# A change to a kernel

A Trainium2 kernel in Tile. Each change is traced through the code before it is run; then its result is given, and at the end why.

## The inputs

From the reference program:

~~~python
kernel_name = 'mk_cond_seq_d2_seqx_r4_2eda0f'
~~~

The reference program's inputs, by name, type and shape:

~~~text
x: float32 [128, 64, 256]
itok_B_0_2: int32 [128]
itok_B_0_15: int32 [128]
L0_cond_w1_nr: float32 [256, 256]
L0_cond_b1_nr: float32 [256]
L0_cond_w2_nr: float32 [256, 256]
L0_cond_b2_nr: float32 [256]
L0_cond_w1_tsr: float32 [256, 256]
L0_cond_b1_tsr: float32 [256]
L0_cond_w2_tsr: float32 [256, 256]
L0_cond_b2_tsr: float32 [256]
L0_cond_w1_sr: float32 [256, 512]
L0_cond_b1_sr: float32 [512]
L0_cond_w2_sr: float32 [512, 256]
L0_cond_b2_sr: float32 [256]
L0_cond_w3_sr: float32 [256, 256]
L0_cond_b3_sr: float32 [256]
L0_cond_gamma: float32 [256]
L0_cond_beta: float32 [256]
L1_cond_down_W: float32 [64, 256]
L1_cond_down_b: float32 [64]
L1_cond_up_W: float32 [256, 64]
L1_cond_up_b: float32 [256]
L1_cond_expert_W: float32 [16, 64, 64]
L1_cond_expert_b: float32 [16, 64]
L1_cond_domain_emb: float32 [16, 64]
L1_cond_ln_gamma: float32 [256]
L1_cond_ln_beta: float32 [256]
~~~

## The kernel

This version passes the check below.

~~~python
from contextlib import ExitStack
import numpy as np
import concourse.bass as bass
import concourse.bacc as bacc
import concourse.tile as tile
from concourse import mybir
from concourse.bass_utils import run_bass_kernel_spmd
F32 = mybir.dt.float32
F16 = mybir.dt.float16
I32 = mybir.dt.int32
U8 = mybir.dt.uint8
AF = mybir.ActivationFunctionType
ALU = mybir.AluOpType
AX = mybir.AxisListType
ET = mybir.EngineType
PSUM = bass.MemoryType.PSUM
P = 128
B, S, H, A, E = 128, 64, 256, 64, 16
SC = 64.0
EPS = 1e-5
NE = E + 2
LEAD = 5
NMAX = {"S": 32, "N": 34, "T": 32}
BASE = {"S": 0, "N": 32, "T": 66}
NT = 98
SLOTS = 4 * NT
FAR = 1000.0
BIG = 8192.0
YD = H + A
AHEAD = 3
LAST = 100
XBYTES = P * 2 * S * 4
UBYTES = P * 2 * H * 2
XMAX = (B - 1) * XBYTES
UMAX = (NE - 1) * UBYTES
class Pack:
    def __init__(self, **parts):
        self.at, n = {}, 0
        for k, a in parts.items():
            self.at[k] = (n, a.shape[1:])
            n += int(np.prod(a.shape[1:]))
        self.array = np.ascontiguousarray(
            np.concatenate([a.reshape(a.shape[0], -1) for a in parts.values()], axis=1)
        )
    def view(self, t, k):
        n, shape = self.at[k]
        v = t[:, n : n + int(np.prod(shape))]
        if len(shape) == 2:
            v = v.rearrange("p (a b) -> p a b", a=shape[0])
        return v
def layout(x, itok_B_0_2, itok_B_0_15, **w):
    f = lambda a: np.ascontiguousarray(np.asarray(a))
    w = {k.replace("L0_cond_", "").replace("L1_cond_", ""): f(v) for k, v in w.items()}
    two = lambda a: f(a.reshape(-1, P, a.shape[1]).transpose(1, 0, 2))
    col = lambda a: f(a.reshape(-1, P).T)
    rep = lambda a, n=P: f(np.broadcast_to(a.reshape(1, -1), (n, a.size)))
    r = np.arange(P, dtype=np.float32)
    packs = {
        "ids": Pack(cls=f(itok_B_0_2).reshape(B, 1), dom=f(itok_B_0_15).reshape(B, 1)),
        "pc": Pack(tri=(r[:, None] < r[None, :]).astype(np.float32), bid=r[:, None],
                   ident=np.eye(P, dtype=np.float32)),
        "pd": Pack(dwT=two(w["down_W"].T), gamc=col(w["gamma"]), betc=col(w["beta"]),
                   dwb=np.tile(w["down_b"], 2).reshape(P, 1), b1s=col(w["b1_sr"]), b2s=col(w["b2_sr"]),
                   b1n=col(w["b1_nr"]), b1t=col(w["b1_tsr"]), bos=col(w["b3_sr"]), bon=col(w["b2_nr"]),
                   bot=col(w["b2_tsr"])),
        "w1s": Pack(w=two(w["w1_sr"])),
        "wos": Pack(wo=two(w["w3_sr"]), woT=two(w["w3_sr"].T)),
        "w2s": Pack(w=two(w["w2_sr"])),
        "wn": Pack(w1=two(w["w1_nr"]), wo=two(w["w2_nr"]), woT=two(w["w2_nr"].T)),
        "wt": Pack(w1=two(w["w1_tsr"]), wo=two(w["w2_tsr"]), woT=two(w["w2_tsr"].T)),
        "rows": Pack(gam=rep(w["gamma"], 1), lng=rep(w["ln_gamma"], 1), lnb=rep(w["ln_beta"], 1)),
        "brow": Pack(n=rep(w["b2_nr"], 1), t=rep(w["b2_tsr"], 1), upb=rep(w["up_b"], 1), beta=rep(w["beta"], 1)),
        "ex": Pack(w=f(np.concatenate([w["expert_W"]] * 2, axis=1).transpose(1, 0, 2))),
        "eb": Pack(b=f(w["expert_b"].T), emb=f(w["domain_emb"].T)),
        "upT": Pack(w=f(np.concatenate([w["up_W"].T, w["up_W"].T], axis=0))),
    }
    arrays = {"xT": f(f(x).reshape(B, S, 2, P).transpose(0, 3, 2, 1)).reshape(B, P, 2 * S)}
    arrays.update({k: p.array for k, p in packs.items()})
    return arrays, packs
class Builder:
    def __init__(self, tc, nc, d, packs, out):
        self.tc, self.nc, self.d, self.packs, self.out = tc, nc, d, packs, out
    def sb(self, name, shape, dt=F32):
        return self.sp.tile(shape, dt, name=name)
    def load(self, name, eng=None, dt=F32, rows=None):
        src = self.d[name]
        n = rows or src.shape[0]
        t = self.sb("i_" + name, [n, src.shape[1]], dt)
        (eng or self.nc.sync).dma_start(t, src.to_broadcast([n, src.shape[1]]) if rows else src)
        pack = self.packs[name]
        return {k: pack.view(t, k) for k in pack.at}
    def build(self):
        tc = self.tc
        with ExitStack() as es:
            es.enter_context(tc.manual_schedule())
            self.sp = es.enter_context(tc.tile_pool(name="sp", bufs=1))
            self.pp = es.enter_context(tc.tile_pool(name="pp", bufs=1, space=PSUM))
            self.y = [self.pp.tile([P, 2, 512], F32, name=f"y{i}") for i in range(2)]
            self.hid = [self.pp.tile([P, 512], F32, name=f"hid{i}") for i in range(2)]
            self.pdTb = self.pp.tile([P, 4, P], F32, name="pdT")
            self.pdT = self.pdTb[:, 0]
            self.pup = self.pp.tile([P, 2, H], F32, name="pup")
            dp = es.enter_context(tc.tile_pool(name="dp", bufs=1, space=bass.MemoryType.DRAM))
            self.utd = dp.tile([NE, P, 2 * H], F16, name="utd")
            self.buffers()
            self.prologue()
            self.cascade()
    def buffers(self):
        t2 = lambda n, s, dt=F32: [self.sb(f"{n}{i}", s, dt) for i in range(2)]
        self.xr = [self.sb(f"xr{i}", [P, 4, 2 * S]) for i in range(AHEAD + 1)]
        self.xfirst = {(c, p): self.sb(f"xf{c}{p}", [P, 4, 2 * S]) for c in "NT" for p in range(AHEAD)}
        self.xh1, self.xl1 = t2("xh", [P, 2, 258], F16), t2("xl", [P, 2, 258], F16)
        self.xh, self.xl = ([t[:, :, 0:256] for t in ts] for ts in (self.xh1, self.xl1))
        self.g, self.gh, self.gl = t2("g", [P, 2, 256]), t2("gh", [P, 2, 256], F16), t2("gl", [P, 2, 256], F16)
        self.s1g = self.sb("s1g", [P, 4, 256])
        self.s1h, self.s1l = self.sb("s1h", [P, 4, 256], F16), self.sb("s1l", [P, 4, 256], F16)
        self.st = t2("st", [P, 12])
        self.v, self.rs, self.nm1 = t2("v", [P, 4]), t2("rs", [P, 4]), t2("nm1", [P, 2])
        self.ds = t2("ds", [P, 2, A])
        self.zt = t2("zt", [P, 2, H])
        self.hg, self.t1, self.t2 = t2("hg", [P, P]), t2("t1", [P, 2, P], F16), t2("t2", [P, 2, P], F16)
        self.u = t2("u", [P, 4, 2 * H], F16)
        self.y2, self.o = t2("y2", [P, 2, H]), t2("o", [P, 2, H])
        self.idx = {c: self.sb("idx" + c, [P, LEAD], I32) for c in "SNT"}
        self.lu = {c: self.sb("lu" + c, [1, 4], I32) for c in "SNT"}
        self.lf = self.sb("lf", [P, 1], F16)
    def split(self, src, hi, lo, scale=SC, dve=False):
        nc = self.nc
        if dve:
            nc.vector.tensor_scalar(hi, src, scale, None, ALU.mult)
        else:
            nc.scalar.activation(hi, src, AF.Copy, scale=scale)
        nc.vector.scalar_tensor_tensor(lo, src, scale, hi, ALU.mult, ALU.subtract)
    def split_pool(self, src, wide, hi, lo):
        nc = self.nc
        nc.scalar.activation(wide, src, AF.Copy, scale=SC)
        nc.scalar.activation(hi, src, AF.Copy, scale=SC)
        nc.gpsimd.tensor_tensor(lo, wide, hi, ALU.subtract)
    def prologue(self):
        nc, sb = self.nc, self.sb
        V = nc.vector
        ids = self.load("ids", dt=I32)
        pc = self.load("pc", eng=nc.scalar)
        exw = self.load("ex")["w"]
        upT = self.upT = self.load("upT", eng=nc.scalar)["w"]
        pd = self.pd = self.load("pd", eng=nc.scalar)
        w1s = self.load("w1s", eng=nc.scalar)["w"]
        w2s = self.load("w2s", eng=nc.scalar)["w"]
        self.ident, self.bid, self.tri = pc["ident"], pc["bid"], pc["tri"]
        rowS = sb("rowS", [P, 128])
        nc.gpsimd.iota(rowS, [[1, 128]], base=-int(FAR), channel_multiplier=0, allow_small_or_imprecise_dtypes=True)
        self.mhalf = sb("mhalf", [P, 4])
        nc.gpsimd.memset(self.mhalf, -0.5)
        warm = sb("warm", [P, 4])
        nc.scalar.activation(warm, self.mhalf, AF.Gelu)
        self.ut = sb("ut", [P, NE, 2 * H], F16)
        nc.gpsimd.memset(self.ut[A:P, :, H : 2 * H], 0.0)
        row = sb("row", [P, SLOTS])
        nc.gpsimd.iota(row, [[1, SLOTS]], base=0, channel_multiplier=0, allow_small_or_imprecise_dtypes=True)
        ones = sb("ones", [P, P])
        nc.gpsimd.memset(ones, 1.0)
        avg = sb("avg", [P, P])
        nc.gpsimd.memset(avg, 1.0 / H)
        base = sb("base", [P, 4])
        nc.gpsimd.memset(base[:, 0:1], 0.0)
        nc.gpsimd.memset(base[:, 1:2], 4.0 * BASE["N"])
        nc.gpsimd.memset(base[:, 2:3], 4.0 * BASE["T"])
        for i in range(2):
            nc.gpsimd.memset(self.t1[i][A:P], 1.0)
        self.W = {}
        for c in "NT":
            self.W[c + "b"] = sb("bias" + c, [P, YD], F16)
            nc.gpsimd.memset(self.W[c + "b"], 0.0)
        self.one16 = sb("one16", [P, P], F16)
        nc.gpsimd.memset(self.one16, 1.0)
        m = sb("m", [P, 4])
        V.tensor_scalar(m[:, 0:1], ids["cls"], 2, None, ALU.is_equal)
        bid16 = sb("bid16", [P, 1], F16)
        V.tensor_copy(bid16, self.bid)
        pr, pr2 = self.hid
        nc.tensor.matmul(pr[:, 0:1], self.tri, m[:, 0:1], start=True, stop=True)
        dS = sb("dS", [P, 1])
        V.scalar_tensor_tensor(dS, m[:, 0:1], -FAR, pr[:, 0:1], ALU.mult, ALU.add)
        oh = sb("oh", [P, SLOTS], F16)
        V.tensor_scalar(oh[:, 0:128], rowS, dS, None, ALU.is_equal)
        nc.tensor.matmul(pr2[0:1, 0:128], bid16, oh[:, 0:128], start=True, stop=True)
        self.tx = sb("tx", [1, 128], I32)
        V.tensor_scalar(self.tx, pr2[0:1, 0:128], float(XBYTES), None, ALU.mult)
        for p in range(AHEAD):
            self.fetch_x("S", p, self.values(self.tx[:, 4 * p : 4 * p + 4], XMAX))
            if p == 0:
                self.late_wos = self.load("wos")
        self.eb = self.load("eb")
        self.brow = self.load("brow", rows=33)
        rk, ms = sb("rk", [P, 8]), sb("ms", [P, 1])
        ti, ti2 = sb("ti", [P, 4], I32), sb("ti2", [P, 4], I32)
        tf = self.tf = sb("tf", [P, 4])
        cnt = sb("cnt", [P, 3])
        cnti = self.cnti = sb("cnti", [P, 6], I32)
        dest, ev = sb("dest", [P, 1]), sb("ev", [P, 4])
        ev16 = sb("ev16", [P, 1], F16)
        dg = sb("dg", [P, 2, A])
        dgc = self.dgc = sb("dgc", [P, 2, A])
        pdt = self.pdT
        b32 = sb("b32", [P, P], F16)
        self.idh, self.idl = sb("idh", [P, 2, P + A], F16), sb("idl", [P, 2, A], F16)
        def ranks():
            nc.tensor.matmul(pr[:, 0:4], self.tri, m, start=True, stop=True)
            nc.tensor.matmul(pr[:, 4:8], ones, m, start=True, stop=True)
        def average():
            for k in range(2):
                nc.tensor.matmul(pdt[:, 0:A], avg, dg[:, k], start=(k == 0), stop=(k == 1))
        ts, tt = V.tensor_scalar, V.tensor_tensor
        steps = [
            lambda: ts(m[:, 1:2], ids["cls"], 0, None, ALU.is_equal),
            lambda: ts(m[:, 2:3], ids["cls"], 1, None, ALU.is_equal),
            lambda: ts(ev[:, 0:1], ids["dom"], -1.0, float(E), ALU.max, ALU.min),
            lambda: V.tensor_reduce(ms, m[:, 0:3], AX.X, ALU.add),
            lambda: ts(ev[:, 1:2], ev[:, 0:1], -1.0, E + 1.0, ALU.is_equal, ALU.mult),
            lambda: ts(m[:, 3:4], ms, -1.0, 1.0, ALU.mult, ALU.add),
            ranks,
            lambda: ts(ev[:, 2:3], ev[:, 0:1], float(E), None, ALU.is_equal),
            lambda: ts(b32, self.bid.to_broadcast([P, P]), 32.0, -BIG, ALU.mult, ALU.add),
            lambda: tt(ev[:, 3:4], ev[:, 1:2], ev[:, 2:3], ALU.add),
            lambda: V.tensor_copy(rk, pr[:, 0:8]),
            lambda: tt(ev16, ev[:, 3:4], ev[:, 0:1], ALU.add),
            lambda: ts(ti, rk[:, 4:8], 3.0, None, ALU.add),
            lambda: tt(base[:, 0:3], base[:, 0:3], rk[:, 0:3], ALU.add),
            lambda: ts(ti2, ti, 2, None, ALU.arith_shift_right),
        ]
        steps2 = [
            lambda: V.tensor_copy(tf, ti2),
            lambda: ts(dg[:, 0], pd["dwT"][:, 0], pd["gamc"][:, 0:1], None, ALU.mult),
            lambda: ts(base[:, 3:4], tf[:, 1:2], 4.0, 4.0 * BASE["N"], ALU.mult, ALU.add),
            lambda: (ts(dg[:, 1], pd["dwT"][:, 1], pd["gamc"][:, 1:2], None, ALU.mult), average()),
            lambda: tt(base[:, 3:4], base[:, 3:4], rk[:, 3:4], ALU.add),
            lambda: V.tensor_copy(cnt, tf[:, 0:3]),
            lambda: tt(base, base, m, ALU.mult),
            lambda: tt(cnt[:, 1:2], tf[:, 1:2], tf[:, 3:4], ALU.add),
            lambda: V.tensor_reduce(dest, base, AX.X, ALU.add),
            lambda: ts(cnti[:, 0:3], cnt, float(LEAD), None, ALU.max),
            lambda: ts(oh, row, dest, None, ALU.is_equal),
            lambda: ts(cnti[:, 3:6], cnti[:, 0:3], 1, None, ALU.bitwise_and),
        ]
        for f in steps:
            f()
        ew = self.ew = sb("ew", [P, E, A], F16)
        nc.scalar.activation(ew, exw, AF.Copy, scale=SC)
        V.scalar_tensor_tensor(ew[A:P], exw[A:P], SC, ew[A:P], ALU.mult, ALU.subtract)
        self.uh, self.ul = sb("uh", [P, H], F16), sb("ul", [P, H], F16)
        self.split(upT, self.uh, self.ul)
        w1h, w1l = sb("w1sh", [P, 2, 2 * H], F16), sb("w1sl", [P, 2, 2 * H], F16)
        for k in range(2):
            self.split(w1s[:, k], w1h[:, k], w1l[:, k])
        self.W["S1"] = (w1h, w1l)
        self.b1 = sb("b1", [P, 4])
        bh, bl = self.xh1[0][:, :, 256], self.xl1[0][:, :, 256]
        V.tensor_copy(bh, pd["bos"])
        tt(bl, pd["bos"], bh, ALU.subtract)
        w2h, w2l = sb("w2sh", [P, 4, H], F16), sb("w2sl", [P, 4, H], F16)
        wide = sb("wide", [P, 4, H])
        self.expert_products(range(0, 3))
        for i in range(2):
            sl = slice(2 * i, 2 * i + 2)
            self.split_pool(w2s[:, sl], wide[:, sl], w2h[:, sl], w2l[:, sl])
            if i == 0:
                self.xsplit("S", 0)
        self.W["S2"] = (w2h, w2l)
        for f in steps2:
            f()
        nc.gpsimd.tensor_scalar(self.idh[:, 0, 0:P], self.ident, SC, None, ALU.mult)
        nc.gpsimd.tensor_scalar(self.idh[:, 1, A : A + P], self.ident, SC, None, ALU.mult)
        self.expert_splits(0)
        for k in range(2):
            tt(dgc[:, k], dg[:, k], pdt[:, 0:A], ALU.subtract)
        self.dest_ready = (row, oh, ev16, b32, bid16)
        self.expert_splits(1)
    def tables(self):
        nc, sb, V = self.nc, self.sb, self.nc.vector
        row, oh, ev16, b32, bid16 = self.dest_ready
        p1, p2 = self.pup.rearrange("p a b -> p (a b)"), self.pdTb.rearrange("p a b -> p (a b)")[:, 0:SLOTS]
        nc.tensor.matmul(p2[0:1], bid16, oh, start=True, stop=True)
        nc.tensor.matmul(p1[0:1, 0:SLOTS], ev16, oh, start=True, stop=True)
        self.tab = sb("tab", [1, NT + 1, 8], I32)
        nc.gpsimd.memset(self.tab[:, NT - AHEAD :, 0:4], 0)
        nc.gpsimd.memset(self.tab[:, 0, 4:8], 0)
        for o, ps, bytes_ in (
            (self.tab[:, 0 : NT - AHEAD, 0:4], p2[0:1, 4 * AHEAD :], XBYTES),
            (self.tab[:, 1:, 4:8], p1[0:1, 0:SLOTS], UBYTES),
        ):
            V.tensor_scalar(o, ps.rearrange("o (t j) -> o t j", j=4), float(bytes_), None, ALU.mult)
    def store_rows(self):
        nc, sb, V = self.nc, self.sb, self.nc.vector
        p1 = self.pdTb.rearrange("p a b -> p (a b)")
        r = sb("r32", [P, 1])
        for j in range(4):
            nc.gpsimd.iota(r[32 * j : 32 * j + 32], [[0, 1]], base=int(BIG), channel_multiplier=1,
                           allow_small_or_imprecise_dtypes=True)
        self.sidx = sb("sidx", [P, NT], I32)
        for j in range(4):
            s = slice(32 * j, 32 * j + 32)
            V.tensor_scalar(self.sidx[s], p1[s, 0:SLOTS].rearrange("p (t j) -> p t j", j=4)[:, :, j], r[s], None, ALU.add)
    def prep(self, c, w):
        self.split_first(c, w["w1"])
        self.out_products(c, w["woT"])
        self.out_weights(c, w["wo"])
    def out_products(self, c, woT):
        nc = self.nc
        pup = self.pup.rearrange("p a b -> p (a b)")
        for m in range(2):
            for k in range(2):
                nc.tensor.matmul(
                    pup[:, m * A : (m + 1) * A], woT[:, k, m * P : (m + 1) * P], self.dgc[:, k],
                    start=(k == 0), stop=(k == 1),
                )
        if c != "s":
            for k in range(2):
                nc.tensor.matmul(
                    pup[0:33, P : P + A], self.pd["bo" + c][:, k : k + 1].to_broadcast([P, 33]), self.dgc[:, k],
                    start=(k == 0), stop=(k == 1),
                )
    def out_weights(self, c, wo):
        sb, V = self.sb, self.nc.vector
        pup = self.pup.rearrange("p a b -> p (a b)")
        wd, br = sb(f"wd{c}", [P, 2, A]), sb(f"br{c}", [33, YD])
        V.tensor_copy(wd, pup[:, 0 : 2 * A].rearrange("p (m a) -> p m a", m=2))
        if c != "s":
            V.tensor_copy(br[:, P : P + A], pup[0:33, P : P + A])
        h, l = sb(f"wo{c}h", [P, 2, YD], F16), sb(f"wo{c}l", [P, 2, YD], F16)
        for s, o in ((slice(0, P), slice(0, P)), (slice(P, H), slice(P + A, YD))):
            self.split(wo[:, :, s], h[:, :, o], l[:, :, o], dve=True)
        self.split(wd, h[:, :, P : P + A], l[:, :, P : P + A], dve=True)
        self.W[c.upper() + "o"] = (h, l)
        if c == "s":
            return
        for s, o in ((slice(0, P), slice(0, P)), (slice(P, H), slice(P + A, YD))):
            V.tensor_copy(br[:, o], self.brow[c][:, s])
        bh, bl = sb(f"bh{c}", [33, YD], F16), sb(f"bl{c}", [33, YD], F16)
        self.split(br, bh, bl, dve=True)
        bias = self.W[c.upper() + "b"]
        V.tensor_copy(bias[0:1], bh[0:1])
        V.tensor_copy(bias[32:33], bl[32:33])
    def split_first(self, c, w):
        h, l = self.sb(f"w1{c}h", [P, 2, H], F16), self.sb(f"w1{c}l", [P, 2, H], F16)
        self.split(w, h, l)
        self.W[c.upper() + "1"] = (h, l)
    def factors(self):
        nc, V, row = self.nc, self.nc.vector, self.dest_ready[0]
        nn = NMAX["N"]
        nf = self.sb("nf", [P, nn])
        V.tensor_scalar(nf, row[:, 0:nn], self.tf[:, 1:2], None, ALU.is_lt)
        self.bn, self.nf16 = self.sb("bn", [P, 2, nn]), self.sb("nf16", [P, nn], F16)
        for k in range(2):
            V.tensor_scalar(self.bn[:, k], nf, self.pd["b1n"][:, k : k + 1], None, ALU.mult)
        V.tensor_copy(self.nf16, nf)
        self.sn = self.sb("sn", [P, nn])
        V.tensor_scalar(self.sn, nf, 1.0 / SC, None, ALU.mult)
    def expert_ps(self, i):
        t, b = ((0, 0), (1, 0), (0, 1), (1, 1), (0, 0), (1, 0), (1, 1), (1, 0))[i]
        return self.y[t][:, b].rearrange("p (e f) -> p e f", e=2)
    def expert_products(self, todo):
        nc, ew = self.nc, self.ew
        for i in todo:
            for j in range(2):
                w = ew[:, 2 * i + j]
                o = self.expert_ps(i)[:, j]
                for h in (0, A):
                    nc.tensor.matmul(o[h : h + A], w, self.uh, start=True, stop=False, tile_position=(0, h))
                for h in (0, A):
                    nc.tensor.matmul(o[h : h + A], w[0:A], self.ul[0:A], start=False, stop=True, tile_position=(0, h))
    def expert_splits(self, i):
        nc, ut = self.nc, self.ut
        s = slice(2 * i, 2 * i + 2)
        if i < E // 2:
            src, scale = self.expert_ps(i), 1.0 / SC
        else:
            src, scale = self.upT.unsqueeze(1).to_broadcast([P, 2, H]), SC
        nc.scalar.activation(ut[:, s, 0:H], src, AF.Copy, scale=scale)
        nc.vector.scalar_tensor_tensor(
            ut[0:A, s, H : 2 * H], src[0:A], scale, ut[0:A, s, 0:H], ALU.mult, ALU.subtract)
    def bias_operands(self):
        sb, V = self.sb, self.nc.vector
        self.bt, self.ub, self.dw2 = sb("bt", [A, NE]), sb("ub", [NE, H]), sb("dw2", [P, 2, 2, A])
        exb, emb = self.eb["b"], self.eb["emb"]
        V.tensor_tensor(self.bt[:, 0:E], exb, emb, ALU.add)
        V.tensor_copy(self.bt[:, E : E + 1], emb[:, 0:1])
        V.tensor_copy(self.bt[:, E + 1 : NE], emb[:, E - 1 : E])
        V.tensor_tensor(self.ub, self.brow["upb"][0:NE], self.brow["beta"][0:NE], ALU.add)
        for j in range(2):
            V.tensor_copy(self.dw2[:, :, j], self.pd["dwT"])
    def bias_products(self):
        nc = self.nc
        row, oh, ev16, b32, bid16 = self.dest_ready
        nc.tensor.matmul(self.pdTb.rearrange("p a b -> p (a b)")[:, 0:SLOTS], b32, oh, start=True, stop=True)
        nc.tensor.matmul(self.pup[0:NE, 0], self.bt, self.upT[0:A], start=True, stop=True)
        for k in range(2):
            nc.tensor.matmul(
                self.pup[:, 1, 0:1], self.dw2[:, k].rearrange("p a b -> p (a b)"), self.pd["betc"][:, k : k + 1],
                start=(k == 0), stop=(k == 1),
            )
    def biases(self):
        nc, sb, V, ut = self.nc, self.sb, self.nc.vector, self.ut
        self.db, bb = sb("db", [P, 1]), sb("bb", [NE, H])
        bbh, bbl = sb("bbh", [NE, H], F16), sb("bbl", [NE, H], F16)
        V.tensor_tensor(bb, self.pup[0:NE, 0], self.ub, ALU.add)
        V.tensor_tensor(self.db, self.pup[:, 1, 0:1], self.pd["dwb"], ALU.add)
        self.split(bb, bbh, bbl, dve=True)
        self.bb = bbh, bbl
    def read_counts(self):
        _, v = self.nc.values_load_multi_w_load_instructions(
            self.cnti[0:1, 0:6], min_val=0, max_val=max(NMAX.values()),
            skip_runtime_bounds_check_because="tile counts of at most 34",
        )
        self.counts = {
            c: self.nc.s_assert_within(n, LEAD, NMAX[c], skip_runtime_bounds_check_because="at least LEAD, see above")
            for c, n in zip("SNT", v[0:3])
        }
        self.odd = dict(zip("SNT", v[3:6]))
    def values(self, ap, hi, eng=ET.SP):
        _, v = self.nc.values_load_multi_w_load_instructions(
            ap, engines=[eng], min_val=0, max_val=hi,
            skip_runtime_bounds_check_because="batch numbers and expert rows worked out above",
        )
        return v
    def xbuf(self, c, p):
        return self.xfirst.get((c, p), self.xr[p % (AHEAD + 1)])
    def fetch_x(self, c, p, v):
        dst = self.xbuf(c, p)
        for j, n in enumerate(v):
            self.copy_from(dst[:, j], self.d["xT"], n, XBYTES)
    def copy_from(self, dst, src, start, size):
        src = src.rearrange("a p f -> (a p f)").bitcast(U8)[bass.ds(start, size)]
        self.nc.sync.dma_start(dst.bitcast(U8), src.rearrange("(p f) -> p f", p=P))
    def fetch_first(self, c, p):
        self.fetch_x(c, p, self.values(self.tab[:, BASE[c] + p - AHEAD, 0:4], XMAX))
    def fetch(self, c, p):
        v = self.values(self.tab[:, BASE[c] + p], XMAX)
        if p + AHEAD < NMAX[c]:
            self.fetch_x(c, p + AHEAD, v[0:4])
        return v[4:8]
    def fetch_u(self, c, p, v):
        for j in reversed(range(4)):
            e = self.nc.s_assert_within(v[j], 0, UMAX, skip_runtime_bounds_check_because="rows worked out above")
            dst = self.u[p % 2][:, j]
            if c == "S" and p < 2:
                self.nc.sync.dma_start(dst, self.ut[:, bass.ds(e // UBYTES, 1)].rearrange("p o f -> p (o f)"))
            else:
                self.copy_from(dst, self.utd, e, UBYTES)
    def xsplit(self, c, p):
        if p >= NMAX[c]:
            return
        nc = self.nc
        src = self.xbuf(c, p).rearrange("p j (k t) -> p k j t", k=2)
        h = self.xh[p % 2].rearrange("p k (j t) -> p k j t", j=4)
        l = self.xl[p % 2].rearrange("p k (j t) -> p k j t", j=4)
        if c == "S":
            for k in range(2):
                b = self.pd["bos"][:, k : k + 1]
                nc.scalar.activation(h[:, k], src[:, k], AF.Identity, bias=b)
                nc.vector.scalar_tensor_tensor(l[:, k], src[:, k], b, h[:, k], ALU.add, ALU.subtract)
        else:
            nc.scalar.activation(h, src, AF.Copy)
            nc.gpsimd.tensor_tensor(l, src, h, ALU.subtract)
    def mm3(self, out, w, m, rhs, nk):
        nc = self.nc
        (wh, wl), (rh, rl) = w, rhs
        order = [(a, rh, k) for k in range(nk) for a in (wh, wl)] + [(wh, rl, k) for k in range(nk)]
        for n, (a, b, k) in enumerate(order):
            nc.tensor.matmul(out, a[:, k, m * P : (m + 1) * P], b[:, k], start=(n == 0), stop=(n == 3 * nk - 1))
    def L1(self, c, p):
        nc = self.nc
        new = (c, p) == ("S", 0)
        x = (self.xh1[0], self.xl1[0]) if new else (self.xh[p % 2], self.xl[p % 2])
        for m in range(4 if c == "S" else 2):
            ps = self.hid[m % 2]
            if new:
                self.mm3(ps[:, 0:257], self.W["S1"], m, [t[:, :, 0:257] for t in x], 2)
                nc.vector.scalar_tensor_tensor(
                    self.b1[:, m : m + 1], ps[:, 256:257], -1.0 / SC, self.pd["b1s"][:, m : m + 1], ALU.mult, ALU.add)
            else:
                self.mm3(ps[:, 0:256], self.W[c + "1"], m, x, 2)
            ps = ps[:, 0:256]
            if c == "S":
                nc.scalar.activation(self.s1g[:, m], ps, AF.Gelu, bias=self.b1[:, m : m + 1], scale=1.0 / SC)
                if m % 2:
                    self.hl(*(t[:, m - 1 : m + 1] for t in (self.s1g, self.s1h, self.s1l)))
            elif c == "T":
                nc.scalar.activation(self.g[p % 2][:, m], ps, AF.Gelu, bias=self.pd["b1t"][:, m : m + 1], scale=1.0 / SC)
            else:
                nc.scalar.activation(
                    self.g[p % 2][:, m], ps, AF.Gelu, bias=self.bn[:, m, p : p + 1], scale=self.sn[:, p : p + 1])
    def hl(self, g, h, l):
        self.nc.scalar.activation(h, g, AF.Copy)
        self.nc.gpsimd.tensor_tensor(l, g, h, ALU.subtract)
    def ghi(self, p):
        self.nc.scalar.activation(self.gh[p % 2], self.g[p % 2], AF.Copy)
    def glo(self, p):
        self.nc.gpsimd.tensor_tensor(self.gl[p % 2], self.g[p % 2], self.gh[p % 2], ALU.subtract)
    def L2(self, p):
        nc = self.nc
        for m in range(2):
            ps = self.hid[m % 2][:, 0:256]
            self.mm3(ps, self.W["S2"], m, (self.s1h, self.s1l), 4)
            nc.scalar.activation(self.g[p % 2][:, m], ps, AF.Gelu, bias=self.pd["b2s"][:, m : m + 1], scale=1.0 / SC)
        self.ghi(p)
        self.glo(p)
    def X(self, c, p):
        nc = self.nc
        xh, xl = self.xh[p % 2], self.xl[p % 2]
        for par in range(2):
            y = self.y[p % 2][:, par]
            mm = lambda s, a, k, b, start=False: nc.tensor.matmul(
                y[:, s], a[:, k, par::2], b, start=start, stop=False)
            mid = slice(P, P + A)
            if c == "S":
                mm(slice(0, P + A), xh, 0, self.idh[:, 0], start=True)
                mm(slice(P + A, YD), xh, 1, self.idh[:, 1, A:])
                mm(mid, xh, 1, self.idh[:, 1, 0:A])
            else:
                f = self.one16
                if c == "N":
                    f = (self.lf if p >= LAST else self.nf16[:, p : p + 1]).to_broadcast([P, P])
                nc.tensor.matmul(y[:, 0:YD], f, self.W[c + "b"], start=True, stop=False)
                mm(slice(0, P + A), xh, 0, self.idh[:, 0])
                mm(slice(P, YD), xh, 1, self.idh[:, 1])
            for k in range(2):
                mm(mid, xh, k, self.idl[:, k])
            mm(slice(0, P + A), xl, 0, self.idh[:, 0])
            mm(slice(P, YD), xl, 1, self.idh[:, 1])
    def G(self, c, p):
        nc = self.nc
        wh, wl = self.W[c + "o"]
        gh, gl = self.gh[p % 2], self.gl[p % 2]
        for par in range(2):
            y = self.y[p % 2][:, par, 0:YD]
            order = [(gh, b, k) for k in range(2) for b in (wh, wl)] + [(gl, wh, k) for k in range(2)]
            for n, (a, b, k) in enumerate(order):
                nc.tensor.matmul(y, a[:, k, par::2], b[:, k], start=False, stop=(n == 5))
    def yv(self, p):
        y = self.y[p % 2][:, :, 0 : 2 * (P + A)].rearrange("p e (s c) -> p e s c", s=2)
        return y[:, :, :, 0:P]
    def stats1(self, p):
        V = self.nc.vector
        V.bn_stats(self.st[p % 2][:, 0:6], self.yv(p).rearrange("p e s c -> p s c e"))
    def var(self, back, fin):
        a, b = 0 if back else 2, 4 if fin else 2
        p = (back or fin)[1] % 2
        self.nc.vector.tensor_scalar(
            self.v[p][:, a:b], self.st[p][:, 2 + 3 * a : 3 * b : 3], 1.0 / H, SC * SC * EPS, ALU.mult, ALU.add)
    def pow(self, back, fin):
        a, b = 0 if back else 2, 4 if fin else 2
        p = (back or fin)[1] % 2
        self.nc.gpsimd.tensor_tensor(self.rs[p][:, a:b], self.v[p][:, a:b], self.mhalf[:, a:b], ALU.pow)
    def nmean1(self, p):
        self.nc.vector.scalar_tensor_tensor(
            self.nm1[p % 2], self.st[p % 2][:, 1:6:3], -1.0, self.rs[p % 2][:, 0:2], ALU.mult, ALU.mult)
    def dscale(self, p):
        for par in range(2):
            self.nc.scalar.activation(
                self.ds[p % 2][:, par], self.y[p % 2][:, par, P : P + A], AF.Copy, scale=self.rs[p % 2][:, par : par + 1],
            )
    def norm1(self, p):
        for par in range(2):
            self.nc.scalar.activation(
                self.zt[p % 2][:, par].rearrange("p (s c) -> p s c", s=2), self.yv(p)[:, par], AF.Identity,
                bias=self.nm1[p % 2][:, par : par + 1], scale=self.rs[p % 2][:, par : par + 1],
            )
    def dT(self, p):
        for par in range(2):
            self.nc.tensor.matmul(
                self.pdT[par * A : (par + 1) * A], self.ds[p % 2][:, par], self.ident, start=True, stop=True,
                tile_position=(0, par * A),
            )
    def dgelu(self, p):
        nc, t1, t2, g = self.nc, self.t1[p % 2], self.t2[p % 2], self.hg[p % 2]
        nc.scalar.activation(g, self.pdT, AF.Gelu, bias=self.db)
        for par, own in enumerate((slice(0, A), slice(A, P))):
            nc.scalar.activation(t2[own, par], g[own], AF.Copy)
        for par, own in enumerate((slice(0, A), slice(A, P))):
            nc.scalar.activation(t1[0:A, par], g[own], AF.Copy)
    def dlo(self, p):
        V, t2, g = self.nc.vector, self.t2[p % 2], self.hg[p % 2]
        for par, (own, other) in enumerate(((slice(0, A), slice(A, P)), (slice(A, P), slice(0, A)))):
            V.tensor_tensor(t2[other, par], g[own], t2[own, par], ALU.subtract)
    def up(self, p):
        nc = self.nc
        t1, t2, u = self.t1[p % 2], self.t2[p % 2], self.u[p % 2]
        for par in range(2):
            for n in range(2):
                for j in range(4):
                    s = slice(32 * j, 32 * j + 32)
                    o = self.pup[s, par]
                    if n == 0:
                        nc.tensor.matmul(o, t2[:, par, s], u[:, j, 0:H], start=True, stop=False, tile_position=(0, 32 * j))
                    else:
                        nc.tensor.matmul(
                            o, t1[0 : A + 2, par, s], u[0 : A + 2, j, H : 2 * H], start=False, stop=True,
                            tile_position=(0, 32 * j),
                        )
    def scaled(self, p):
        z = self.zt[p % 2]
        self.nc.vector.tensor_tensor(z, z, self.gam.unsqueeze(1).to_broadcast([P, 2, H]), ALU.mult)
    def second(self, p):
        self.nc.vector.tensor_tensor(self.y2[p % 2], self.zt[p % 2], self.pup, ALU.add)
    def stats2(self, p):
        V = self.nc.vector
        V.bn_stats(self.st[p % 2][:, 6:12], self.y2[p % 2].rearrange("p e c -> p c e"))
    def centred2(self, p):
        V, y2, st = self.nc.vector, self.y2[p % 2], self.st[p % 2]
        for par in range(2):
            V.scalar_tensor_tensor(
                y2[:, par], y2[:, par], st[:, 7 + 3 * par : 8 + 3 * par], self.lng, ALU.subtract, ALU.mult)
    def norm2(self, p):
        V, o, y2 = self.nc.vector, self.o[p % 2], self.y2[p % 2]
        for par in range(2):
            V.scalar_tensor_tensor(
                o[:, par], y2[:, par], self.rs[p % 2][:, 2 + par : 3 + par], self.lnb, ALU.mult, ALU.add)
    def store(self, c, p):
        if p >= LAST:
            k = self.tail.index(p)
            idx = self.idx[c][:, k : k + 1]
        else:
            idx = self.sidx[:, BASE[c] + p : BASE[c] + p + 1]
        inst = self.nc.gpsimd.indirect_dma_start(
            out=self.out.rearrange("b (r e) f -> (b r) (e f)", e=2),
            out_offset=bass.IndirectOffsetOnAxis(ap=idx, axis=0),
            in_=self.o[p % 2].rearrange("p e f -> p (e f)"), in_offset=None,
            bounds_check=B * 32 - 1, oob_is_err=False,
        )
        self.tc.declare_no_dep(inst.ins, group="stores", reason="each store is for batches of its own")
        self.tc.add_to_no_dep_group("stores", inst.ins)
    STEADY_S = "stats2 stats1 var dgelu pow store L2 early X dlo scaled L1 dscale centred2 nmean1 up second norm2 norm1 G dT xsplit"
    STEADY = "stats2 stats1 var dgelu pow store L1 X dlo scaled ghi xsplit dscale centred2 nmean1 up second norm2 norm1 glo G dT"
    FIRST_S = "stats2 stats1 var leave dgelu X x0 pow L2 dlo scaled dscale centred2 nmean1 up second norm2 norm1 dT L1 G ghi glo store xsplit"
    FIRST = "dgelu stats2 stats1 var leave pow X x0 G dlo scaled dscale centred2 nmean1 up second norm2 norm1 L1 ghi store glo dT xsplit"
    GAP = "stats2 stats1 var dgelu pow xsplit L1 dlo scaled dscale ghi centred2 nmean1 up second norm2 norm1 glo store dT"
    TAIL = "dgelu stats2 stats1 var leave pow X store G dlo scaled dscale centred2 nmean1 up second norm2 norm1 dT"
    BY_CLASS = "L1 early X G store xsplit x0".split()
    def body(self, tiles, order, at={}, x0=None, nxt=None):
        cur, prev, back, last, fin, out = tiles
        v = None
        crossing = prev and not (cur and cur[0] == prev[0])
        if cur and not crossing and cur not in (("S", 0), ("S", 1)):
            v = self.fetch(*cur)
        parts = {
            "stats2": (self.stats2, fin), "stats1": (self.stats1, back), "dgelu": (self.dgelu, last),
            "store": (self.store, out), "L2": (self.L2, prev), "X": (self.X, prev), "dlo": (self.dlo, last),
            "scaled": (self.scaled, last), "L1": (self.L1, cur), "early": (self.L1, cur), "ghi": (self.ghi, cur), "glo": (self.glo, cur),
            "dscale": (self.dscale, back), "centred2": (self.centred2, fin), "nmean1": (self.nmean1, back),
            "up": (self.up, last), "second": (self.second, last), "norm2": (self.norm2, fin),
            "norm1": (self.norm1, back), "G": (self.G, prev), "dT": (self.dT, back),
            "x0": (self.xsplit, x0), "xsplit": (self.xsplit, nxt),
        }
        for name in order.split():
            if name == "leave":
                if prev and prev[1] == self.tail[-1]:
                    self.leave2(prev[0])
            elif name in ("var", "pow"):
                if back or fin:
                    getattr(self, name)(back, fin)
            else:
                f, t = parts[name]
                if t:
                    f(*t) if name in self.BY_CLASS else f(t[1])
            if name in at:
                v = at[name]() or v
        if "fetch" in at:
            at["fetch"]()
        if crossing:
            self.fetch_u(*prev, self.values(self.lu[prev[0]], UMAX))
            if cur:
                self.fetch(*cur)
        elif prev:
            self.fetch_u(*prev, v)
        if "end" in at:
            at["end"]()
    def steady(self, c, p, at={}):
        t = [(c, p - i) if p >= i else None for i in range(6)]
        early = c == "S" and p in (1, 2)
        order = self.STEADY_S if c == "S" else self.STEADY
        order = order.replace(" L1" if early else " early", "")
        self.body(t, order, at, nxt=(c, p + 1))
    def cascade(self):
        tc, nc = self.tc, self.nc
        before = None
        for c in "SNT":
            if before is None:
                self.opening()
            else:
                self.turn(before, c)
            with ExitStack() as es:
                for p in range(LEAD, NMAX[c]):
                    es.enter_context(tc.If(self.counts[c] > p))
                    self.steady(c, p)
            before = c
        self.turn(before, None)
    def opening(self):
        nc = self.nc
        first = lambda c, p: lambda: self.fetch_first(c, p)
        def splits(*todo):
            for i in todo:
                self.expert_splits(i)
        def zero_mid():
            self.out_products("s", self.late_wos["woT"])
            self.expert_products(range(3, 6))
            for k, s in ((0, slice(P, P + A)), (1, slice(0, A))):
                self.split(self.dgc[:, k], self.idh[:, k, s], self.idl[:, k], dve=True)
        def zero_split():
            splits(2, 3)
            self.out_weights("s", self.late_wos["wo"])
        def zero_end():
            splits(4)
            self.bias_operands()
            self.tables()
            self.fetch("S", 0)
            return self.fetch("S", 1)
        def one_early():
            splits(5)
        def one_mid():
            self.expert_products(range(6, 8))
            self.bias_products()
        def loads():
            self.wn, self.wt = self.load("wn"), self.load("wt")
            rows = self.load("rows", rows=P)
            self.gam, self.lng, self.lnb = rows["gam"], rows["lng"], rows["lnb"]
            for i in range(2):
                nc.sync.dma_start(self.ut[A + i : A + i + 1, :, H : 2 * H], self.bb[i])
        def keep():
            nc.gpsimd.dma_start(self.utd.rearrange("e p f -> p e f"), self.ut)
            for p in range(AHEAD):
                self.fetch_first("N", p)
        def one():
            splits(6, 7, 8)
            self.biases()
            self.store_rows()
        def two():
            self.prep("n", self.wn)
            self.factors()
            nc.gpsimd.tensor_scalar(self.gam, self.gam, SC, None, ALU.mult)
        def three():
            self.prep("t", self.wt)
            self.read_counts()
        s = lambda p: ("S", p) if p >= 0 else None
        plan = (
            {"L1": zero_mid, "xsplit": zero_split},
            {"L2": zero_end, "early": one_early, "G": one_mid, "xsplit": one, "fetch": loads},
            {"xsplit": two, "end": keep},
            {"xsplit": three},
            {},
        )
        for p, at in enumerate(plan):
            self.steady("S", p, at)
    def turn(self, a, c):
        with self.tc.If(self.odd[a] == 1) as odd:
            self.change(a, c, LAST + 4, 1)
        with odd.Else():
            self.change(a, c, LAST + 5, 0)
    def change(self, a, c, L, gap):
        self.leave(a, L)
        tile = lambda q: (c, q) if q >= 0 else (a, L + 1 + q)
        if not c:
            for p in range(LEAD):
                t = [(a, L + 1 + p - i) if 1 + p <= i else None for i in range(6)]
                self.body(t, self.TAIL)
            return
        for p in range(-gap, LEAD):
            if p < 0 or (p == 0 and not gap):
                t = [None if gap else (c, 0)] + [(a, L + 1 - i) for i in range(1, 6)]
                self.body(t, self.FIRST_S if a == "S" else self.FIRST, x0=(c, 0), nxt=(c, 1) if not gap else None)
            elif p == 0:
                t = [(c, 0), None] + [(a, L + 1 - i) for i in range(1, 5)]
                self.body(t, self.GAP, nxt=(c, 1))
            else:
                t = [(c, p - i) if i <= p else (a, L + 1 + p - i + gap) if p - i + gap < 0 else None for i in range(6)]
                self.body(t, self.STEADY, nxt=(c, p + 1))
            if c == "N" and 0 <= p < AHEAD:
                self.fetch_first("T", p)
    def leave(self, a, L):
        n = self.counts[a]
        self.tail = [L - i for i in reversed(range(LEAD))]
        if a == "N":
            self.nc.vector.tensor_copy(self.lf, self.nf16[:, bass.ds(n - 1, 1)])
    def leave2(self, a):
        n = self.counts[a]
        self.nc.vector.tensor_copy(self.lu[a], self.tab[:, bass.ds(n + BASE[a], 1), 4:8].rearrange("o t j -> o (t j)"))
        self.nc.vector.tensor_copy(self.idx[a], self.sidx[:, bass.ds(n + (BASE[a] - LEAD), LEAD)])
def kernel(**inputs):
    arrays, packs = layout(**inputs)
    nc = bacc.Bacc("TRN2", target_bir_lowering=False, num_devices=1)
    d = {
        k: nc.dram_tensor(f"in_{k}", a.shape, mybir.dt.from_np(a.dtype), kind="ExternalInput").ap()
        for k, a in arrays.items()
    }
    out = nc.dram_tensor("out_0_dram", (B, S, H), F32, kind="ExternalOutput").ap()
    with tile.TileContext(nc) as tc:
        Builder(tc, nc, d, packs, out).build()
    r = run_bass_kernel_spmd(nc, [{f"in_{k}": a for k, a in arrays.items()}], core_ids=[0])
    return r.results[0]["out_0_dram"]
~~~

## The check

Each version is built for the chip and then run in the instruction-level simulator with its race detector on. The run must end, and the outputs must be finite and agree with the reference within bounds. A version can fail by a data race, a semaphore race, a deadlock, NaN or inf, wrong values, a read of memory that it has not written, or a refusal by the build. The simulator fills memory that was never written with NaN and refuses most reads of bytes that still belong to an earlier tile. Tile gives a tile its slot at its first write; tiles of one tag take their slots in the order in which the code first writes them, while other ready work may be reordered; a deadlock over slots is found when the kernel is built.

## Change 1, to the kernel above

~~~diff
--- before.py
+++ after.py
@@ -629,7 +629,7 @@
         )
         self.tc.declare_no_dep(inst.ins, group="stores", reason="each store is for batches of its own")
         self.tc.add_to_no_dep_group("stores", inst.ins)
-    STEADY_S = "stats2 stats1 var dgelu pow store L2 early X dlo scaled L1 dscale centred2 nmean1 up second norm2 norm1 G dT xsplit"
+    STEADY_S = "stats2 stats1 var dgelu pow store L2 early X dlo scaled L1 dscale centred2 nmean1 up second norm2 norm1 xsplit G dT"
     STEADY = "stats2 stats1 var dgelu pow store L1 X dlo scaled ghi xsplit dscale centred2 nmean1 up second norm2 norm1 glo G dT"
     FIRST_S = "stats2 stats1 var leave dgelu X x0 pow L2 dlo scaled dscale centred2 nmean1 up second norm2 norm1 dT L1 G ghi glo store xsplit"
     FIRST = "dgelu stats2 stats1 var leave pow X x0 G dlo scaled dscale centred2 nmean1 up second norm2 norm1 L1 ghi store glo dT xsplit"
~~~

### Trace

1. One hunk. In `STEADY_S` the name `xsplit` moves from the end, after `G dT`, to between `norm1` and `G`. Directly touched: the tiles `xh`/`xl` written by `xsplit`, the `y` banks written by `G`, and `pdT` written by `dT`. Because `body` runs `at[name]()` right after each name, every hook keyed `"xsplit"` moves too, relative to a hook keyed `"G"`.

2. Does `xsplit(c, p+1)` overwrite an operand that is still to be read? At p=3 it writes `xh[0]`, `xl[0]` for tile 4. `X(S,2)` read index 0 earlier in the same body, and `G` reads only `gh`, `gl` and `W["So"]`. `L1(S,3)` used index 1. No reader of the old contents remains behind the moved writes, and Tile orders the writes after `X`. This part closes.

3. Hooks by trip, from `plan`. p=0: `L1: zero_mid`, `xsplit: zero_split`. Here prev and back are None, so `G` and `dT` emit nothing and carry no hooks; the trip is unchanged. p=2: `xsplit: two`, p=3: `xsplit: three`, and neither trip has a `G` hook. `two` runs `prep("n")` on `pup`, with `y` untouched; `G` needs `W["So"]`, set at p=0. p=4 has no hooks. Those trips hold.

4. p=1 has both: `"G": one_mid` and `"xsplit": one`. Old order: `one_mid`, then `one`. New order: `one`, then `one_mid`. What does `one` consume? `splits(6, 7, 8)`, `self.biases()`, `self.store_rows()`. What does `one_mid` produce? `expert_products(range(6, 8))` and `bias_products()`. So each consumer is now traced before its producer. Tile derives dependencies from the traced order, so no wait restores the intended one; the later matmuls merely wait for the early reads.

5. Are the early expert reads finite? `expert_ps(6)` is entry (1,1): `y[1][:, 1]`, last filled by product 3, which writes both 64-partition halves and both 256-column parts. `expert_ps(7)` is (1,0), last filled by product 5. At p=1 `X(S,0)` writes only `y[0]`. These reads return experts 6, 7 and 10, 11 in place of 12 to 15: finite but wrong values in `ut`. Split 8 reads `upT` only.

6. `biases` next: `V.tensor_tensor(bb, self.pup[0:NE, 0], self.ub, ALU.add)` reads partitions 0 to 17, columns 0 to 255 of `pup`. Which earlier instructions wrote those? `out_products("s")` at p=0 wrote flat columns 0 to 127 on 128 partitions (the `P : P + A` part is skipped for `"s"`). `tables`, in `zero_end` at p=1, wrote `p1[0:1, 0:SLOTS]`, that is 392 columns on partition 0 alone. `up` needs `last`, index 3 of the tile list, so its first call is at p=3.

7. Hence partitions 1 to 17, columns 128 to 255 of `pup` have never been written in this kernel when `bb` is computed. The matmul that should fill them, `self.pup[0:NE, 0], self.bt, self.upT[0:A]`, now follows. Could written bits from partition 0's matmul count as data? The Trainium skill's PSUM page says that a matmul sets bits across its quadrant yet leaves the data of inactive partitions untouched, so no values appear there.

8. The same body adds more such reads. `self.pup[:, 1, 0:1]` is flat column 256, written on partition 0 only. `store_rows` reads `pdTb` flat columns up to 391 on all partitions, whereas `average` wrote columns 0 to 63 and `tables` partition 0; partitions 1 and up beyond column 63 are empty.

9. Does the build stop earlier? All Python names exist: `eb`, `brow`, `bt` and `ub` by `bias_operands` under `L2`, `dest_ready` from the prologue, and `self.bb` is set before `loads`. Shapes, engines and tile sizes are unchanged, and each tag has its own slot. Reads before later writes make a forward chain, with no cycle.

10. Ranking: step 5 yields stale values silently; steps 6 to 8 read never-written PSUM on every schedule, in unconditional opening code, before any output depends on them. The forecast is a stop on a read of unwritten memory, first at `bb` in `biases`; the NaN fill showing as a non-finite value is the nearest alternative description.

Verdict before the run: it reads memory that it has not written, or goes out of bounds (chance of passing: 2 in 100).

### Result

The version read memory that it had not written, or went out of bounds.

~~~text
RuntimeError: Attempt to read data for psum tensor pup_68 (id: 6) accessed memory that's partially uninitialized
~~~

## Trying a fix

Steps 4, 6 and 7 found it: the message's `pup_68` is `pup`, read by `bb` in `biases` before `bias_products`, because the `"xsplit": one` hook moved ahead of `"G": one_mid` at p=1. The repair must trace `one` after `one_mid`; this also mends steps 5 and 8.

~~~diff
--- before.py
+++ after.py
@@ -744,5 +744,5 @@
         plan = (
             {"L1": zero_mid, "xsplit": zero_split},
-            {"L2": zero_end, "early": one_early, "G": one_mid, "xsplit": one, "fetch": loads},
+            {"L2": zero_end, "early": one_early, "G": one_mid, "dT": one, "fetch": loads},
             {"xsplit": two, "end": keep},
             {"xsplit": three},
~~~

`dT` is now the last name, and its hook runs even though `back` is None at p=1. So `one` again follows `one_mid` and precedes `loads`, which needs `self.bb`; `xsplit` keeps its new place. The remaining risk is that `two` and `three` now precede `G` and `dT` at p=2 and p=3. They use `pup`, weights and counts, not `y` or `pdT`, and each operand they need is set earlier, so that risk is small. Chance of passing: 93 in 100.

The patched version passed the check.

The run confirms that `one` again follows `one_mid` and that `xsplit` before `G dT` passes in the bodies with `STEADY_S` that ran; a body under a `tc.If` on the tile count runs only where the count reaches it. The run does not show behaviour on a chip, where the patched version was not run. The patch cures the fault and adds no order beyond the original: `dT` emits nothing at p=1. No part of the change is given up. Calling `one` at the end of the `"G"` hook would also serve.

## Why change 1 failed

The deciding rule is that a read of PSUM must follow the instructions that write it in traced order; the refusal comes from the check. Before the change the name order alone, `G dT xsplit`, kept the hooks right. The message names no instruction; the `bb` add is likely. A chip would be harmed (not run): by the code, `bb`, `db` and `sidx` would take stale PSUM, and `ut` the wrong experts.

The trace in hindsight. Steps 4, 6 and 7 decided it and hold. The recount agrees: `SLOTS` is 4 × 98 = 392, `NE` is 18, and `up` first runs at p=3. Step 5 also holds: `expert_ps(6)` and `expert_ps(7)` share places with products 3 and 5. The patched version has neither this fault nor those of steps 5 and 8. The result settles that the stop is on `pup`, not on `pdTb`, and that it comes as a refused read, not as NaN in a result. The pass also bears out steps 2 and 3 on the moved `xsplit` and on the hooks of the other trips.

To carry over. When a name moves in an order string whose entries also trigger hooks, list the hooks of each trip and check that each producing hook or named part, here the hook `one_mid`, still precedes its consumer, here `one`.
